# Gate/up phase of a Strassen AdaLN kernel: result and tail stores moved from the GpSimd queue to the SP queue, SP loads rescheduled per group, and the first output split placed later on ScalarE and VectorE

A Trainium2 kernel in raw Bass, reviewed for correctness before it was run.

## The reference

~~~python
import numpy as np
import jax
import jax.numpy as jnp
def _softmax(x, axis=-1):
    return jax.nn.softmax(x, axis=axis)
def _gelu(x):
    return jax.nn.gelu(x, approximate=True)
def _silu(x):
    return jax.nn.silu(x)
def _sigmoid(x):
    return jax.nn.sigmoid(x)
def _layernorm(x, axis=-1, eps=1e-05):
    m = jnp.mean(x, axis=axis, keepdims=True)
    v = jnp.var(x, axis=axis, keepdims=True)
    return (x - m) / jnp.sqrt(v + eps)
def _scatter_add(tgt, idx, src, axis=0):
    return tgt.at[idx].add(src)
def _segment_sum(src, seg, n):
    return jax.ops.segment_sum(src, seg, n)
kernel_name = 'mk_adaln_d1_jaxref_r4_dd7f69'
def setup_inputs(seed: int=0):
    np.random.seed(seed)
    _w = jnp.asarray
    def _L0_attn_setup():
        import jax, jax.numpy as jnp
        import numpy as np
        BH = 32
        BW = 32
        key = jax.random.key(seed)
        k1, k2, k3, k4 = jax.random.split(key, 4)
        B, S, K, N = (2, 512, 1024, 1024)
        data = jax.random.normal(k1, (B, S, K), dtype=jnp.float32)
        weight = jax.random.normal(k2, (N, K), dtype=jnp.float32) * 0.02
        bias = jax.random.normal(k3, (N,), dtype=jnp.float32) * 0.02
        Nb, Kb = (N // BH, K // BW)
        block_on = jax.random.uniform(k4, (Nb, Kb)) < 0.3
        mask = jnp.repeat(jnp.repeat(block_on, BH, axis=0), BW, axis=1).astype(jnp.int32)
        return {'data': data, 'mask': mask, 'weight': weight, 'bias': bias}
    _L0_attn_in = _L0_attn_setup()
    def _L0_ffn_setup():
        import jax, jax.numpy as jnp
        import numpy as np
        D_MODEL = 1024
        D_FF = 2752
        def _dequant_matmul(x, w_int, s):
            w = w_int.astype(jnp.float32) * s
            return x @ w.T
        key = jax.random.key(seed)
        ks = jax.random.split(key, 7)
        x = jax.random.normal(ks[0], (4, 512, D_MODEL), dtype=jnp.float32)
        gate_w = jax.random.randint(ks[1], (D_FF, D_MODEL), -128, 128, dtype=jnp.int32)
        up_w = jax.random.randint(ks[2], (D_FF, D_MODEL), -128, 128, dtype=jnp.int32)
        down_w = jax.random.randint(ks[3], (D_MODEL, D_FF), -128, 128, dtype=jnp.int32)
        gate_s = jax.random.uniform(ks[4], (D_FF, 1), dtype=jnp.float32) * 0.01
        up_s = jax.random.uniform(ks[5], (D_FF, 1), dtype=jnp.float32) * 0.01
        down_s = jax.random.uniform(ks[6], (D_MODEL, 1), dtype=jnp.float32) * 0.01
        return {'x': x, 'gate_w': gate_w, 'gate_s': gate_s, 'up_w': up_w, 'up_s': up_s, 'down_w': down_w, 'down_s': down_s}
    _L0_ffn_in = _L0_ffn_setup()
    _L0_c = _w((lambda *s: np.random.randn(*s).astype(np.float32) * 0.05)(1, 1024))
    _L0_wmod = _w((lambda *s: np.random.randn(*s).astype(np.float32) * 0.05)(1024, 6 * 1024) * 1024 ** (-0.5))
    _d = {'L0_attn_data': _L0_attn_in['data'], 'L0_attn_mask': _L0_attn_in['mask'], 'L0_attn_weight': _L0_attn_in['weight'], 'L0_attn_bias': _L0_attn_in['bias'], 'L0_ffn_gate_w': _L0_ffn_in['gate_w'], 'L0_ffn_gate_s': _L0_ffn_in['gate_s'], 'L0_ffn_up_w': _L0_ffn_in['up_w'], 'L0_ffn_up_s': _L0_ffn_in['up_s'], 'L0_ffn_down_w': _L0_ffn_in['down_w'], 'L0_ffn_down_s': _L0_ffn_in['down_s'], 'L0_c': _L0_c, 'L0_wmod': _L0_wmod}
    _x0 = _d['L0_attn_data']
    _d['L0_attn_data'] = jax.random.normal(jax.random.fold_in(jax.random.key(seed), 1), (1, 2048, 1024), dtype=_x0.dtype)
    del _x0
    return _d
def reference(L0_attn_data, L0_attn_mask, L0_attn_weight, L0_attn_bias, L0_ffn_gate_w, L0_ffn_gate_s, L0_ffn_up_w, L0_ffn_up_s, L0_ffn_down_w, L0_ffn_down_s, L0_c, L0_wmod):
    def _L0_attn_ref(data, mask, weight, bias):
        import jax, jax.numpy as jnp
        import numpy as np
        BH = 32
        BW = 32
        N, K = weight.shape
        Nb, Kb = (N // BH, K // BW)
        bm = mask.reshape(Nb, BH, Kb, BW).sum(axis=(1, 3)) > 0
        wb = weight.reshape(Nb, BH, Kb, BW) * bm[:, None, :, None].astype(weight.dtype)
        w = wb.reshape(N, K)
        out = jnp.einsum('bsk,nk->bsn', data, w) + bias
        return out
    def _L0_ffn_ref(x, gate_w, gate_s, up_w, up_s, down_w, down_s):
        import jax, jax.numpy as jnp
        import numpy as np
        D_MODEL = 1024
        D_FF = 2752
        def _dequant_matmul(x, w_int, s):
            w = w_int.astype(jnp.float32) * s
            return x @ w.T
        batch, seq_len, hidden = x.shape
        x_flat = x.reshape(-1, hidden).astype(jnp.float32)
        gate = _dequant_matmul(x_flat, gate_w, gate_s)
        up = _dequant_matmul(x_flat, up_w, up_s)
        h = jax.nn.silu(gate) * up
        out = _dequant_matmul(h, down_w, down_s)
        return out.astype(x.dtype).reshape(batch, seq_len, hidden)
    x = L0_attn_data
    mod = (_silu(L0_c) @ L0_wmod).reshape(L0_c.shape[0], 6, 1, -1)
    sa, ca, ga, sb, cb, gb = (mod[:, 0], mod[:, 1], mod[:, 2], mod[:, 3], mod[:, 4], mod[:, 5])
    ga = (2 * (ga >= 0) - 1) * jnp.maximum(jnp.abs(ga), 0.25)
    gb = (2 * (gb >= 0) - 1) * jnp.maximum(jnp.abs(gb), 0.25)
    h = _layernorm(x, axis=-1) * (1 + ca) + sa
    x = x + ga * _L0_attn_ref(h, L0_attn_mask, L0_attn_weight, L0_attn_bias)
    h = _layernorm(x, axis=-1) * (1 + cb) + sb
    x = x + gb * _L0_ffn_ref(h, L0_ffn_gate_w, L0_ffn_gate_s, L0_ffn_up_w, L0_ffn_up_s, L0_ffn_down_w, L0_ffn_down_s)
    return x
_drawn_inputs = setup_inputs
def setup_inputs(seed=0):
    import zlib
    import numpy as np
    out = dict(_drawn_inputs(seed))
    spreads = {}
    factors = {'L0_attn_bias': 7.937}
    for name, (base, spread) in spreads.items():
        noise = np.random.default_rng([zlib.crc32(name.encode()), seed]).standard_normal(out[name].shape)
        drawn = base * np.exp(spread * noise) if base else spread * noise
        out[name] = jnp.asarray(drawn.astype(out[name].dtype))
    for name, factor in factors.items():
        out[name] = (out[name] * factor).astype(out[name].dtype)
    return out
~~~

## The kernel before

This version passed the check below.

Parts that the change does not touch are left out, as marked.

~~~python
from contextlib import ExitStack
import concourse.bass as bass
from concourse import mybir
F32 = mybir.dt.float32
F16 = mybir.dt.float16
I32 = mybir.dt.int32
ALU = mybir.AluOpType
ACT = mybir.ActivationFunctionType
AXX = mybir.AxisListType.X
P = 128
EPS = 1e-5
GATE_FLOOR = 0.25
def adaln_kernel(nc, data, mask, weight, bias, gate_w, gate_s, up_w, up_s, down_w, down_s, c_in, wmod, out):
    T, D = data.shape[1], data.shape[2]
    F = gate_w.shape[0]
    Q = 32
    A = P // Q
    KT = D // P
    KA = D // A
    NT = T // P
    H = 512
    FT = F // P
    FL = F - FT * P
    FA = FT * Q
    assert FL == P // 2 and FT % 2 == 1 and D == 2 * H and KA == KT * Q and NT == 16 and FT == 21
    NB = D // Q
    LO = 2048.0
    W_MAX = 128.0
    SMALL = 232
    LAST = NT - 1
    NBLK = 2
    NJ = 4
    NC = 7
    HE = NC * 2 * H
    B11, B21, T1, B22, T3, T2, T4 = range(NC)
    A11, A12, S3, A22, S1, S2, S4 = range(NC)
    NPR = FT // 2
    ORDER = [A11, S3, A12, A22, S1, S2, S4]
    W11, W21, WT3, W22, WT1, WT2, WT4 = range(NC)
    F_FROM = [0, 8, 16]
    F_SIZE = [8, 8, 5]
    x_v = data.rearrange("o (n p) d -> (o n) p d", p=P)
    out_v = out.rearrange("o (n p) d -> (o n) p d", p=P)
    x1_d = nc.dram_tensor("x1_scratch", (NT, P, D), F32).ap()
    bc_d = nc.dram_tensor("combos_scratch", (2, P, HE), F16).ap()
    h2_d = nc.dram_tensor("h2_scratch", (NBLK * NJ, P, NPR * NC * 2 * P), F16).ap()
    h2_v = h2_d.rearrange("(b j) p (i m e) -> b i p j m e", b=NBLK, i=NPR, m=NC)
    hl_d = nc.dram_tensor("h2_left_scratch", (NBLK * NJ, P, 2, 3, P), F16).ap()
    hl_v = hl_d.rearrange("(b j) p h s t -> b h p j (s t)", b=NBLK)
    wd_d = nc.dram_tensor("down_scratch", (P, NC, 4, NPR, P), F16).ap()
    wl_d = nc.dram_tensor("down_left_scratch", (P, 2, 3, H), F16).ap()
# ... lines 52 to 58 left out
    with ExitStack() as ctx:
        ctx.enter_context(nc.allow_non_contiguous_dma(reason="the scales of the weights, once, 22 KB"))
        def sem(name):
            return ctx.enter_context(nc.semaphore(name))
        small = ctx.enter_context(nc.sbuf_tensor("small", [P, SMALL], F32))
        ident = ctx.enter_context(nc.sbuf_tensor("ident", [P, P], F32))[:, :]
        WORK = nc.sbuf_bytes_remaining // 64 * 64
        work = ctx.enter_context(nc.sbuf_tensor("work", [P, WORK // 4], F32))
# ... lines 67 to 72 left out
        SLOT_B = NC * H * 2
        O_BC0 = 0
        O_WC = O_BC0 + NJ * 2 * HE
        O_STG = O_WC + 3 * SLOT_B
        O_TRN = O_STG + 2 * 4 * D
        O_GBS = O_TRN + 4 * D
        O_X = O_GBS + 4 * D
        O_STAGE = O_X + 3 * 2 * HE
# ... lines 81 to 85 left out
        PLACE = [0, 1, 3, 2]
# ... lines 87 to 95 left out
        O_XT = o
        xt = [at(o + 4 * D * k, 4 * D) for k in range(2)]
        o += 2 * 4 * D
        O_XG = o
# ... lines 100 to 107 left out
        O_HF = o
# ... lines 109 to 112 left out
        O_GA = o
# ... lines 114 to 123 left out
        O_TRNB = O_X1 + SLOT_B
        trn_b = at(O_TRNB, 4 * D, I32)
        O_KEEP = O_TRNB + 4 * D
        O_S4 = O_KEEP + 8 * H
        out_s4 = at(O_S4, 4 * H, F16).rearrange("p (j m s t) -> p m s j t", j=NJ, m=1, s=2)
        O_SLICE = O_S4 + 4 * H
# ... lines 130 to 142 left out
        SLICE_GROUP = 3
        SLICE_W = 2 * NPR * D // 2
        HB = 2 * NPR * NC * 2 * P
        QL = 4 * (NT // 2) - 1
        HQ = H // 2
        O_H2 = [0, O_X + 3 * SLICE_W]
        O_WD = {W11: HB, W21: HB + SLICE_W, WT2: O_STG, WT1: O_SLICE, WT3: O_X, W22: O_X + SLICE_W, WT4: O_X + 2 * SLICE_W}
        h2i = [at(oh, HB, F16).rearrange("p (i m s t) -> p i m s t", i=NPR, m=NC, s=2) for oh in O_H2]
        O_HL = [O_STG + SLICE_W, O_H2[1] + HB]
        hli = [at(oh, 2 * 6 * P, F16).rearrange("p (h s t) -> p h s t", h=2, s=3) for oh in O_HL]
        wd = [at(O_WD[m], SLICE_W, F16).rearrange("p (q i d) -> p i q d", q=4, i=NPR) for m in range(NC)]
        O_WL = O_WC + SLOT_B
# ... lines 155 to 160 left out
        PIECE = KT * H
# ... lines 162 to 185 left out
        NF = FT + 1
# ... lines 187 to 206 left out
        pA = ctx.enter_context(nc.psum_tensor("pA", [P, 4, H], F32))
        pB = ctx.enter_context(nc.psum_tensor("pB", [P, 4, H], F32))
# ... lines 209 to 318 left out
        SUMMED = [1, 4, 5, 6, 7, 8, 9]
        ROWS = [0, 2, 3]
        TURNS = [0, 2, 1, 3, 4, 6, 5, 7]
        SK = 3
        GROUPS = [(c, b) for b in range(2) for c in range(SK)]
        GROUPS += [(c, b) for c in range(SK, FT - SK) for b in range(2)]
        GROUPS += [(c, b) for b in range(2) for c in range(FT - SK, FT)]
        NG = len(GROUPS)
        TAIL_BEFORE = {GROUPS.index((FT - 1, 0)): 0, NG - 2: 1}
        NWC = 4
        def last_group_of(c):
            return max(k for k, (cc, _) in enumerate(GROUPS) if cc == c)
        EARLY = 2 * SK
        UNITS = [("gu", c, g) for c in range(SK) for g in range(2)]
        DOWN = [("dnl", 0, 0)] + [("dn", d + 4 * h, f) for d in range(4) for f in range(len(F_SIZE)) for h in range(2)]
        NDN = len(DOWN)
        DOWN_FROM = 13
        turned_in = {}
        FREE = {4: 4, 5: 5, 6: 6}
        for k in range(NG):
            turned_in[k] = []
            for u in range(2 * SK, 2 * FT + 1):
                if k == (FREE[u // 2] if u // 2 in FREE else u - 6):
                    turned_in[k].append(len(UNITS))
                    UNITS.append(("gu", u // 2, u % 2) if u < 2 * FT else ("tail", FT, 0))
            if 0 <= k - DOWN_FROM < NDN:
                turned_in[k].append(len(UNITS))
                UNITS.append(DOWN[k - DOWN_FROM])
        slices_at = {}
        for k in range(KT):
            first = min(us[0] for g, us in turned_in.items() if us and g >= SLICE_GROUP + k - 1)
            slices_at.setdefault(first, []).append(k)
        DOWN_S_BEFORE = turned_in[SLICE_GROUP + KT + 1][0]
        NUNIT = len(UNITS)
        assert NUNIT == 2 * FT + 1 + NDN
        UNIT_INC = 16 * A
        def unit_count(u):
            n = 0
            for w in range(u % 2, u + 1, 2):
                n += 2 * UNIT_INC if UNITS[w][0] == "tail" else UNIT_INC
            return n
        def trn_of(u):
            return trn_b if u >= EARLY and u % 2 else trn_a
        dn_index = {u: n for n, u in enumerate(w for w in range(NUNIT) if UNITS[w][0] in ("dn", "dnl"))}
        TAIL_UNIT = [k[0] for k in UNITS].index("tail")
        def down_stores(n):
            return sum(0 if kind == "dn" and d < 4 else 2 if f == 2 else 1 for kind, d, f in DOWN[:n])
        OUTS = {"even": (A11, S3), "odd": (A12, A22, S1, S2, S4), "plain": (A12, A22)}
        STORES = {A11: (out_even, even_stored), A12: (out_a, a_stored), S1: (out_s12, s12_stored), S4: (out_s4, s4_stored)}
        HOME = {A11: A11, S3: A11, A12: A12, A22: A12, S1: S1, S2: S1, S4: S4}
        def kind_of(g):
            c = GROUPS[g][0]
            return "plain" if c == FT - 1 else ("even", "odd")[c % 2]
        def outs_until(g, m):
            return sum(len(OUTS[kind_of(i)]) for i in range(g)) + OUTS[kind_of(g)].index(m) + 1
        def stores_before(g, home, blk=None):
            return sum(1 + (kind_of(i) == "plain") for i in range(g)
                       if home in OUTS[kind_of(i)] and blk in (None, GROUPS[i][1]))
        def groups_before(g, kind):
            return sum(1 for i in range(g) if kind_of(i) == kind)
        def partner(g):
# ... lines 380 to 390 left out
        MID = {3: 0, 6: 1, 7: 3, 8: 5, 9: 6, **{t: t - 2 for t in range(10, NT + 1)}}
        END = {6: 2, 7: 4, 9: 7}
        SUMS_AT = {6: 1, 7: 3, 8: 5, 10: 7, **{t: t - 2 for t in range(11, LAST + 1, 2)}}
        NCONST = 13
# ... lines 395 to 410 left out
            bits = msum[:, NB * r:NB * (r + 1)].rearrange("p (b o) -> p b o", o=1).to_broadcast([P, NB, Q])
            eng.tensor_tensor(w, w, bits, ALU.mult).then_inc(masked, 1)
        def combos_of(t):
            j = t // 2
            return bc0[j] if j < NJ else bc1[j - NJ] if j - NJ >= 2 else stage
        def stored_pair(q):
            b, j = q // NJ, q % NJ
            return NJ * b + (PLACE[j] if b else j)
        last_five = [bank[2][:, 0:H // 2], bank[4][:, H // 2:H]]
        DOWN_ORDER = [1, 2, 6, 5, 7, 4, 3]
        def down_count(q, product):
            return NC * q + DOWN_ORDER.index(product) + 1
        RESULTS = [(0, 0), (1, 1), (1, 0), (0, 1)]
        def result_at(e):
            t, h = RESULTS[e % 4]
            return 2 * (e // 4) + t, h
        @block.sync
        def _(sp):
            def load_x(t):
                sp.dma_start(xt[par(t)], x_v[t]).then_inc(x_loaded[par(t)], 16)
            def load_piece(m):
# ... lines 432 to 441 left out
                dst = mp[m].rearrange("p (t n) -> p t n", t=KT)
                sp.dma_start(dst, mod_v[:, :, m * H:(m + 1) * H]).then_inc(piece_loaded[m], 16)
            def load_unit(u):
                kind, c, g = UNITS[u]
                s = u % 2
# ... lines 447 to 483 left out
            sp.wait_ge(w_turned, 2 * KT)
            sp.dma_start(gab, bias.rearrange("(o n) -> o n", o=1).to_broadcast([P, D])).then_inc(bias_loaded, 16)
            load_piece(8)
            load_piece(9)
            for s_in, s_col, r in ((gate_s, sgs, 0), (up_s, sus, P // 2)):
                for a in range(A):
                    src = s_in[FA * a:FA * (a + 1), :].rearrange("(c i) o -> i (c o)", i=Q)
                    sp.dma_start(s_col[Q * a:Q * (a + 1), 0:FT], src).then_inc(scales_loaded, 16)
                sp.dma_start(s_col[r:r + FL, FT:NF], s_in[FT * P:F, :]).then_inc(scales_loaded, 16)
            for t in range(1, NT + 1):
# ... lines 494 to 498 left out
                    wait_summed(sp, 8)
                if 8 <= t < 8 + EARLY:
                    load_unit(t - 8)
            for u in range(EARLY, EARLY + 2):
                load_unit(u)
            sp.wait_ge(attn_done, NT)
            for j in range(2):
                sp.wait_ge(stage_stored, 16 * (j + 1))
                sp.dma_start(bc1[j].rearrange("p m s e -> p (m s e)"), bc_d[j]).then_inc(bc1_loaded, 16)
            sp.wait_ge(lo_ready, NT)
            sp.wait_ge(hi_ready, NT)
            for u in range(EARLY + 2, NUNIT):
                if u == DOWN_S_BEFORE:
                    sp.wait_ge(slice_summed, KT - 1)
                    sp.dma_start(down_s_row, down_s.rearrange("n o -> o n").to_broadcast([P, D])).then_inc(down_s_loaded, 16)
                for k in slices_at.get(u, []):
                    if k >= 2:
                        sp.wait_ge(slice_summed, k - 1)
                    sp.dma_start(gb_slice[k % 2], mod_v[:, k, 5 * D:6 * D]).then_inc(slice_loaded[k % 2], 16)
                load_unit(u)
            last_of_blk = [GROUPS.index((FT - 1, b)) for b in range(2)]
            def wait_h2_stored(blk):
                for home, (_, stored) in STORES.items():
                    sp.wait_ge(stored, 16 * stores_before(last_of_blk[blk] + 1, home))
                sp.wait_ge(tail_stored, 32 * (blk + 1))
            def load_h2(q):
                if q >= 2:
                    sp.wait_ge(down_done, down_count(q - 2, 3))
                sp.dma_start(h2i[q % 2].rearrange("p i m s t -> p (i m s t)"), h2_d[stored_pair(q)])\
                  .then_inc(h2_loaded[q % 2], 16)
                sp.dma_start(hli[q % 2].rearrange("p h s t -> p (h s t)"),
                             hl_d[stored_pair(q)].rearrange("p h s t -> p (h s t)")).then_inc(h2_loaded[q % 2], 16)
            def load_wd(m):
                sp.dma_start(at(O_WD[m], SLICE_W, F16), wd_d[:, m].rearrange("p q i d -> p (q i d)")).then_inc(wd_loaded[m], 16)
            sp.wait_ge(p3_done, last_of_blk[0] + 1)
            sp.wait_ge(tail_done, 2)
            sp.wait_ge(unit_cast, NUNIT)
            wait_h2_stored(0)
            load_h2(0)
            sp.wait_ge(down_stored, 16 * down_stores(NDN))
            for m in (W11, W21, WT2):
                load_wd(m)
            sp.wait_ge(tail_ready, 4)
            load_wd(WT1)
            sp.dma_start(wl.rearrange("p c k d -> p (c k d)"), wl_d.rearrange("p c k d -> p (c k d)")).then_inc(wl_loaded, 16)
            sp.wait_ge(p3_done, NG)
            for m in (WT3, WT4, W22):
                load_wd(m)
            for k in range(2):
                sp.wait_ge(x1_stored[k], 16 * (NT - 4) // 2)
            sp.wait_ge(x1_late_stored, 16 * 4)
            def load_x1(e):
                if e >= 4:
                    sp.wait_ge(res_stored[e % 4], 16 * (e // 4))
                n, h = result_at(e)
                sp.dma_start(io[e % 4], x1_d[n, :, h * H:(h + 1) * H]).then_inc(x1_loaded[e % 4], 16)
            for e in range(4):
                load_x1(e)
            wait_h2_stored(1)
            load_h2(1)
            for e in range(QL + 1):
                n, h = result_at(e)
                if e == QL:
                    for part in range(2):
                        cs = slice(HQ * part, HQ * (part + 1))
                        sp.wait_ge(res_ready, e + 1 + part)
                        sp.dma_start(out_v[n, :, H * h + HQ * part:H * h + HQ * (part + 1)], io[e % 4][:, cs])\
# ... lines 566 to 577 left out
        def _(pool):
# ... lines 579 to 614 left out
            def sums(r):
# ... lines 616 to 621 left out
                if r > 3:
                    pool.wait_ge(lo_ready, r - 1)
                    pool.wait_ge(hi_ready, r - 1)
                pool.tensor_tensor(t3, b22, b12, ALU.subtract).then_inc(sums_ready, 1)
                pool.wait_ge(sums_ready, 4 * n + 1)
# ... lines 627 to 629 left out
                pool.wait_ge(sums_ready, 4 * n + 3)
                pool.wait_ge(hi_ready, r)
                pool.wait_ge(lo_ready, r)
                pool.tensor_tensor(b21, b21, t2, ALU.subtract).then_inc(sums_ready, 1)
            def pair_sums(c):
                w = wc[c % NWC]
                pool.wait_ge(unit_cast, UNITS.index(("gu", c, 1)) + 1)
                pool.tensor_tensor(w[:, S1], w[:, S3], w[:, A22], ALU.add).then_inc(pool_sum, 1)
                pool.wait_ge(pool_sum, 3 * c + 1)
                pool.tensor_tensor(w[:, S2], w[:, S1], w[:, A11], ALU.subtract).then_inc(pool_sum, 1)
                pool.tensor_tensor(w[:, S3], w[:, A11], w[:, S3], ALU.subtract).then_inc(pool_sum, 1)
                pool.wait_ge(pool_sum, 3 * c + 3)
                pool.tensor_tensor(w[:, S4], w[:, A12], w[:, S2], ALU.subtract).then_inc(pair_ready, 1)
            rstd_of(0, 2)
            rstd_of(0, 3)
            for t in range(NT + 1):
                if 6 <= t <= LAST - 2:
                    rstd_of(0, t + 2)
                if t in (12, 14):
                    pool.wait_ge(lo_ready, t - 2)
                    pool.wait_ge(hi_ready, t - 2)
                    pool.dma_start(bc_d[(t - 12) // 2], stage.rearrange("p m s e -> p (m s e)")).then_inc(stage_stored, 16)
                if t == 0:
# ... lines 653 to 664 left out
                if t <= LAST:
                    pool.dma_start(x1_d[t], x1_of(t)).then_inc(x1_late_stored if 2 <= t < 6 else x1_stored[par(t)], 16)
                if t in (1, 2, 3, 4):
                    rstd_of(0, t + 3)
                if t in (12, 14):
                    pair_sums((12, 14).index(t))
            def odd_sums(g):
                b, n, before = GROUPS[g][1], 3 * groups_before(g, "odd"), partner(g)
                pool.wait_ge(h2_lo, outs_until(before, S3))
                pool.wait_ge(prod2_ready, g + 1)
                pool.tensor_tensor(keep[b][1], keep[b][1], up[1], ALU.add).then_inc(s_ready, 1)
                pool.wait_ge(s_ready, n + 1)
                pool.tensor_tensor(keep[b][0], keep[b][1], keep[b][0], ALU.subtract).then_inc(s_ready, 1)
                pool.wait_ge(s_ready, n + 2)
                pool.tensor_tensor(gate[1], up[0], keep[b][0], ALU.subtract).then_inc(s_ready, 1)
            def store_outs(g, home):
                c, b = GROUPS[g]
                buf, stored = STORES[home]
                pool.wait_ge(h2_lo, outs_until(g, [m for m in OUTS[kind_of(g)] if HOME[m] == home][-1]))
                n = buf.shape[1]
                src = buf.rearrange("p m s j t -> p j m s t")
                if kind_of(g) == "plain":
                    for half in range(2):
                        pool.dma_start(hl_v[b, half][:, :, 0:2 * P], buf[:, half].rearrange("p s j t -> p j s t"))\
                            .then_inc(stored, 16)
                else:
                    at_ = ORDER.index(home)
                    pool.dma_start(h2_v[b, c // 2][:, :, at_:at_ + n], src).then_inc(stored, 16)
            def combine_down(u):
                kind, d, f = UNITS[u]
                pool.wait_ge(unit_cast, u + 1)
                n = sum(down_steps(w) for w in UNITS[UNITS.index(DOWN[0]):u] if w in DOWN)
                if kind == "dnl":
                    pool.tensor_tensor(dlast[:, D:D + H], dlast[:, 0:H], dlast[:, H:D], ALU.subtract).then_inc(down_combined, 1)
                    pool.wait_ge(down_combined, 1)
                    pool.dma_start(wl_d[:, 1].rearrange("p k d -> p (k d)"), dlast).then_inc(down_stored, 16)
                    return
                k = F_SIZE[f] // 2
                w = dcast[:, :, 0:k]
                pool.tensor_tensor(w[:, WT1], w[:, WT3], w[:, W11], ALU.subtract).then_inc(down_combined, 1)
                pool.wait_ge(down_combined, n + 1)
                pool.tensor_tensor(w[:, WT3], w[:, W22], w[:, WT3], ALU.subtract).then_inc(down_combined, 1)
                pool.tensor_tensor(w[:, WT2], w[:, W22], w[:, WT1], ALU.subtract).then_inc(down_combined, 1)
                pool.wait_ge(down_combined, n + 3)
                pool.tensor_tensor(w[:, WT4], w[:, W21], w[:, WT2], ALU.subtract).then_inc(down_combined, 1)
                if f == 2:
                    pool.tensor_tensor(dleft[:, 2], dleft[:, 0], dleft[:, 1], ALU.subtract).then_inc(down_combined, 1)
                pool.wait_ge(down_combined, n + down_steps(UNITS[u]))
                i = F_FROM[f] // 2
                pool.dma_start(wd_d[:, :, d - 4, i:i + k], w).then_inc(down_stored, 16)
                if f == 2:
                    pool.dma_start(wl_d[:, 0, :, P * (d - 4):P * (d - 3)], dleft).then_inc(down_stored, 16)
            def down_steps(unit):
                kind, d, f = unit
                return 1 if kind == "dnl" else 0 if d < 4 else 5 if f == 2 else 4
            def store_tail(blk, half):
                pool.wait_ge(tail_ready, 2 * blk + half + 1)
                pool.dma_start(hl_v[blk, half][:, :, 2 * P:3 * P], tail_out[half].rearrange("p (j t) -> p j t", j=NJ)).then_inc(tail_stored, 16)
            pool.wait_ge(lo_ready, LAST - 1)
            pair_sums(2)
            for g in range(NG + 1):
                if g in TAIL_BEFORE:
                    for half in range(2):
                        store_tail(TAIL_BEFORE[g], half)
                if g == 1:
                    sums(LAST)
                if g:
                    kind = kind_of(g - 1)
                    if kind == "odd":
                        odd_sums(g - 1)
                    store_outs(g - 1, A11 if kind == "even" else A12)
                    for u in turned_in[g - 1]:
                        if UNITS[u][0] == "dnl" or UNITS[u][0] == "dn" and UNITS[u][1] >= 4:
                            combine_down(u)
                    if kind == "odd":
                        store_outs(g - 1, S1)
                        store_outs(g - 1, S4)
                if g < NG:
                    for u in turned_in[g]:
                        if UNITS[u][0] == "gu" and UNITS[u][2] == 1:
                            pair_sums(UNITS[u][1])
        @block.scalar
        def _(act):
            act.wait_ge(consts_set, NCONST)
            act.wait_ge(c_loaded, 16)
            act.activation(csil, cvec, ACT.Silu).then_inc(silu_c_done, 1)
# ... lines 751 to 756 left out
            act.wait_ge(cols1_ready, 2)
            def shift_scale(dst, src, L):
                for c in range(KT):
                    last = act.activation(dst[:, c, :], src[:, c, :], ACT.Identity,
# ... lines 761 to 783 left out
            def second_input(r):
                act.wait_ge(t_done[1], r + 1)
                if r in (4, 5):
                    act.wait_ge(lo_ready, 2)
                elif r >= 6:
                    act.wait_ge(lo_ready, r if r % 2 == 0 else r - 1)
                shift_scale(hf_of(r)[par(r)].rearrange("p (c t) -> p c t", c=KT), z2T_c, 1).then_inc(hf_ready, 1)
            def hi_part(r):
                dst = combos_of(r)
                hf0, hf1 = hf_of(r)
                if r == 8:
                    act.wait_ge(z_done[1], 6)
                    act.wait_ge(x1_late_stored, 16 * 4)
                if r % 2 == 0:
                    act.wait_ge(hf_ready, r + 1)
# ... lines 799 to 802 left out
                    act.activation(dst[:, B11:B21 + 1, 0], hf0.rearrange("p (m e) -> p m e", m=2), ACT.Copy)\
                       .then_inc(hi_ready, 1)
                else:
                    act.wait_ge(sums_ready, 4 * (r // 2) + 4)
                    act.activation(dst[:, T1:B22 + 1, 0], hf1.rearrange("p (m e) -> p m e", m=2), ACT.Copy)
                    act.activation(dst[:, T3:T2 + 1, 0], tb_of(r).rearrange("p (m e) -> p m e", m=2), ACT.Copy)
                    act.activation(dst[:, T4, 0], hf0[:, H:2 * H], ACT.Copy).then_inc(hi_ready, 1)
            def cast_unit(u):
                kind, c, g = UNITS[u]
                act.wait_ge(unit_turned, u + 1)
                if kind == "gu":
                    if c == NWC - 1 and g == 0:
                        for k in range(2):
                            act.wait_ge(x1_stored[k], 16 * (NT - 4) // 2)
                        act.wait_ge(z_done[1], NT)
                    if c >= NWC and g == 0:
                        act.wait_ge(p3_done, last_group_of(c - NWC) + 1)
                    dst = wc[c % NWC][:, (A11, S3)[g]:(A11, S3)[g] + 2]
                    act.activation(dst.rearrange("p m c f -> p (m c f)"), trn_of(u), ACT.Copy).then_inc(unit_cast, 1)
                elif kind == "tail":
                    act.wait_ge(p3_done, last_group_of(c - NWC) + 1)
                    act.activation(wc[c % NWC][:, 0:2].rearrange("p m c f -> p (m c f)"), trn_of(u), ACT.Copy)\
                       .then_inc(unit_cast, 1)
                elif kind == "dn":
                    act.wait_ge(down_stored, 16 * down_stores(dn_index[u]))
                    n, far = F_SIZE[g], int(c >= 4)
                    src = trn_of(u)[:, 0:n * P].rearrange("p (c d) -> p c d", d=P)
# ... lines 830 to 832 left out
                    act.activation(dcast[:, 2 * far:2 * far + 2, 0:n // 2], src, ACT.Copy)\
                       .then_inc(unit_cast, 1)
                else:
                    act.wait_ge(gb_ready, 1)
                    act.activation(dlast[0:FL, 0:D], trn_of(u)[0:FL, :], ACT.Copy)
                    act.activation(dlast[FL:P, 0:D], trn_of(u)[FL:P, :], ACT.Copy, scale=1.0 / LO).then_inc(unit_cast, 1)
            evacuate(0)
            turn_out(2)
            evacuate(1)
            for t in range(2, NT + 1):
# ... lines 843 to 869 left out
                if 9 <= t < 9 + EARLY:
                    cast_unit(t - 9)
            def take(dst, src):
                return act.activation(dst, src, ACT.Copy)
            def hi_of(g, m):
                kind = kind_of(g)
                if m in (S1, S2, S4):
                    act.wait_ge(s_ready, 3 * groups_before(g, "odd") + (S1, S2, S4).index(m) + 1)
                elif m == S3:
                    act.wait_ge(s3_ready, groups_before(g, "even") + 1)
                else:
                    act.wait_ge((prod1_ready, prod2_ready)[m == A22], g + 1)
                home = HOME[m]
                buf, stored = STORES[home]
                if stores_before(g, home):
                    act.wait_ge(stored, 16 * stores_before(g, home))
                if m == S4 and g < SK:
                    act.wait_ge(lo_ready, NT)
                k = [x for x in ORDER if HOME[x] == home].index(m)
                act.activation(buf[:, k, 0], value_of(g, m).rearrange("p (j t) -> p j t", j=NJ), ACT.Copy,
                               scale=1.0 / LO).then_inc(h2_hi, 1)
            def silu_of(g, half):
                c, _ = GROUPS[g]
                act.wait_ge((gate1_ready, gate2_ready)[half], g + 1)
                act.activation(gate[half], gate[half], ACT.Silu, scale=sgs[:, c:c + 1])\
                   .then_inc((silu1_ready, silu2_ready)[half], 1)
            def tail_of(blk, half):
                n = 2 * blk + half
                lo_h, up_h = slice(0, FL), slice(FL, P)
                act.wait_ge(tail_done, n + 1)
                if n:
                    act.wait_ge(tail_ready, n)
                if n >= 2:
                    act.wait_ge(tail_stored, 16 * (n - 1))
                ps = tail_bank[half]
                act.activation(tail_silu[up_h], ps[lo_h], ACT.Silu, scale=sgs[lo_h, FT:NF]).then_inc(tail_silu_ready, 1)
                act.wait_ge(tail_prod_ready, n + 1)
                act.activation(tail_out[half][lo_h], ps[up_h], ACT.Copy, scale=1.0 / LO)
                act.activation(tail_out[half][up_h], ps[up_h], ACT.Copy, scale=1.0 / LO).then_inc(tail_hi_ready, 1)
            act.wait_ge(z_done[0], NT)
            act.wait_ge(xg_ready, NT)
            for g in range(NG + 1):
# ... lines 912 to 915 left out
                        tail_of(TAIL_BEFORE[g], half)
                if g < NG:
                    act.wait_ge(p1_done, g + 1)
                    if g:
                        act.wait_ge(up1_ready, g)
                        act.wait_ge(up2_ready, g)
                    take(snap1, run_bank[k]).then_inc(snap1_ready, 1)
                    if g == 0:
                        hi_part(LAST - 2)
                if g:
                    hi_of(g - 1, outs[0])
                if g == 2:
                    hi_part(LAST)
                if g:
                    silu_of(g - 1, 1)
                if g < NG:
                    act.wait_ge(p6_done, g + 1)
                    if g:
                        act.wait_ge(gate2_ready, g)
                    take(snap2, run_bank[k]).then_inc(snap2_ready, 1)
                    silu_of(g, 0)
                if g == 1:
                    second_input(LAST)
                if g:
                    hi_of(g - 1, outs[1])
                if g < NG:
                    act.wait_ge(p7_done, g + 1)
                    act.wait_ge(gate1_ready, g + 1)
                    take(snap3, run_bank[k]).then_inc(snap3_ready, 1)
                    if g == 0:
                        second_input(LAST - 1)
                        hi_part(LAST - 1)
                for m in outs[2:]:
                    hi_of(g - 1, m)
# ... lines 950 to 964 left out
        def _(pe):
# ... lines 966 to 998 left out
            def gate_row(v, dst):
                if v == 5:
                    pe.wait_ge(slice_summed, KT)
                else:
                    for h in range(2):
# ... lines 1004 to 1072 left out
            for t in range(2, NT + 1):
# ... lines 1074 to 1098 left out
                if t in END:
                    transpose(1, END[t])
            def product(ps, b, w, terms, first, done):
                n = len(terms)
                for i, (m, mv_) in enumerate(terms):
# ... lines 1104 to 1109 left out
            def third(g):
                c, b = GROUPS[g]
                pe.wait_ge(up2_ready, g + 1)
                product(five_bank[g % 2], b, wc[c % NWC], [(S4, B22)], False, p3_done)
            def tail(blk):
                pe.wait_ge(unit_cast, TAIL_UNIT + 1)
                w = wc[FT % NWC]
                if blk:
                    pe.wait_ge(tail_ready, 2)
                product(tail_bank[0], blk, w, [(0, B11), (1, B21)], True, tail_done)
                product(tail_bank[1], blk, w, [(0, B11), (0, T1), (1, B22)], True, tail_done)
            for g in range(NG):
# ... lines 1122 to 1126 left out
                if g == 0:
                    pe.wait_ge(lo_ready, 2 * NJ)
                    pe.wait_ge(hi_ready, 2 * NJ)
                    pe.wait_ge(pair_free, LAST - 2)
                if g == 1:
                    pe.wait_ge(pair_free, NT - 2)
                    pe.wait_ge(hT1_ready, NT)
                if g == SK:
                    pe.wait_ge(bc1_loaded, 32)
                    pe.wait_ge(lo_ready, NT)
                    pe.wait_ge(hi_ready, NT)
                if g >= 2:
# ... lines 1139 to 1201 left out
            NQ = NT // 2
# ... lines 1203 to 1248 left out
        def _(dve):
# ... lines 1250 to 1426 left out
            def sum_slice(k):
                dve.wait_ge(slice_loaded[k % 2], 16 * (k // 2 + 1))
                if k == 0:
                    dve.tensor_scalar(gbs, gb_slice[0], csil[:, 0:1], None, ALU.mult).then_inc(slice_summed, 1)
                else:
                    dve.wait_ge(slice_summed, k)
                    dve.scalar_tensor_tensor(out=gbs, in0=gb_slice[k % 2], scalar=csil[:, k:k + 1], in1=gbs,
                                             op0=ALU.mult, op1=ALU.add).then_inc(slice_summed, 1)
            def gate_b():
                dve.wait_ge(acc_used, 6)
                clamp_gate(gbs, gb_sign, rowp[1])
                dve.wait_ge(down_s_loaded, 16)
                dve.scalar_tensor_tensor(out=gbs, in0=gbs, scalar=i2, in1=down_s_row,
                                         op0=ALU.mult, op1=ALU.mult).then_inc(gb_ready, 1)
# ... lines 1441 to 1493 left out
            def times(g, half):
                c, b = GROUPS[g]
                dst = up[half]
                if kind_of(g) == "even":
                    dst = keep[b][half]
                    earlier = [i for i in range(g) if kind_of(i) == "odd" and GROUPS[i][1] == b]
                    if earlier:
                        dve.wait_ge(h2_lo, outs_until(earlier[-1], S4))
                    elif b:
                        dve.wait_ge(t_done[1], NT)
                dve.wait_ge((silu1_ready, silu2_ready)[half], g + 1)
                dve.wait_ge((up1_ready, up2_ready)[half], g + 1)
                dve.scalar_tensor_tensor(out=dst, in0=up[half], scalar=sus[:, c:c + 1], in1=gate[half],
                                         op0=ALU.mult, op1=ALU.mult).then_inc((prod1_ready, prod2_ready)[half], 1)
            def lo_of(g, m):
                dve.wait_ge(h2_hi, outs_until(g, m))
                buf = STORES[HOME[m]][0]
                k = [x for x in ORDER if HOME[x] == HOME[m]].index(m)
                dve.scalar_tensor_tensor(out=buf[:, k, 1], in0=buf[:, k, 0], scalar=-LO,
                                         in1=value_of(g, m).rearrange("p (j t) -> p j t", j=NJ),
                                         op0=ALU.mult, op1=ALU.add).then_inc(h2_lo, 1)
            def wait_read(g, half):
                if kind_of(g - 1) == "even":
                    dve.wait_ge((prod1_ready, prod2_ready)[half], g)
                    return
                dve.wait_ge(h2_lo, outs_until(g - 1, (A12, A22)[half]))
                if kind_of(g - 1) == "odd":
                    dve.wait_ge(s_ready, 3 * groups_before(g - 1, "odd") + (3, 1)[half])
            def tail_of(blk, half):
                n = 2 * blk + half
                lo_h, up_h = slice(0, FL), slice(FL, P)
# ... lines 1525 to 1529 left out
                dve.scalar_tensor_tensor(out=tail_out[half][up_h], in0=tail_out[half][up_h], scalar=-LO, in1=ps[up_h],
                                         op0=ALU.mult, op1=ALU.add).then_inc(tail_ready, 1)
            for g in range(NG + 1):
                k = g % 2
                kind = kind_of(g - 1) if g else None
                outs = OUTS[kind] if g else ()
                if g in TAIL_BEFORE:
                    for half in range(2):
                        tail_of(TAIL_BEFORE[g], half)
                if g:
                    lo_of(g - 1, outs[0])
                    dve.wait_ge(p3_done, g)
                    dve.wait_ge(snap2_ready, g)
                    if g >= 2:
                        dve.wait_ge(prod2_ready, g - 1)
                        if kind_of(g - 2) != "plain":
                            dve.wait_ge(h2_lo, outs_until(g - 2, OUTS[kind_of(g - 2)][-1]))
                    hi_plus(gate[1], five_bank[(g - 1) % 2], snap2).then_inc(gate2_ready, 1)
                if g < NG:
                    dve.wait_ge(p2_done, g + 1)
# ... lines 1550 to 1563 left out
                        b = GROUPS[g - 1][1]
                        dve.wait_ge(prod1_ready, g)
                        dve.wait_ge(prod2_ready, g)
                        dve.tensor_tensor(gate[1], keep[b][0], keep[b][1], ALU.subtract).then_inc(s3_ready, 1)
                if g and g < NG:
                    for u in turned_in[g]:
                        if u not in dn_index:
                            turn_unit(u)
                if g:
                    lo_of(g - 1, outs[1])
                if g < NG:
                    dve.wait_ge(p5_done, g + 1)
                    dve.wait_ge(snap3_ready, g + 1)
                    if g:
                        wait_read(g, 1)
                    hi_plus(up[1], five_bank[k], snap3).then_inc(up2_ready, 1)
                if len(outs) > 2:
                    lo_of(g - 1, outs[2])
                if g < NG:
# ... lines 1583 to 1661 left out
_INS = ['L0_attn_data', 'L0_attn_mask', 'L0_attn_weight', 'L0_attn_bias', 'L0_ffn_gate_w', 'L0_ffn_gate_s',
        'L0_ffn_up_w', 'L0_ffn_up_s', 'L0_ffn_down_w', 'L0_ffn_down_s', 'L0_c', 'L0_wmod']
def kernel(**inputs):
# ... lines 1665 to 1669 left out
    for name in _INS:
        a = np.ascontiguousarray(inputs[name])
        arrays[f"in_{name}"] = a
        args.append(nc.dram_tensor(f"in_{name}", a.shape, mybir.dt.from_np(a.dtype), kind="ExternalInput").ap())
    shape = np.asarray(inputs['L0_attn_data']).shape
    out = nc.dram_tensor("out_0", shape, F32, kind="ExternalOutput").ap()
# ... lines 1676 to 1679 left out
~~~

## The change

The stores of the split h2 results and of the tail rows leave the GpSimd queue, so that GpSimd only does its sums and the down-weight combinations. The SP queue now walks the same 43 trips as ScalarE, VectorE and GpSimd. In its trips it issues the weight loads whose staging buffer has just been freed, the stores of the previous group, the modulation slices and the prefetches for the down projection. ScalarE and VectorE handle the first output of a group next to the second, so the snapshots, gates and silus at the start of a trip are no longer held up by it.

~~~diff
--- before.py
+++ after.py
@@ -343,13 +343,8 @@
                     UNITS.append(("gu", u // 2, u % 2) if u < 2 * FT else ("tail", FT, 0))
             if 0 <= k - DOWN_FROM < NDN:
                 turned_in[k].append(len(UNITS))
                 UNITS.append(DOWN[k - DOWN_FROM])
-        slices_at = {}
-        for k in range(KT):
-            first = min(us[0] for g, us in turned_in.items() if us and g >= SLICE_GROUP + k - 1)
-            slices_at.setdefault(first, []).append(k)
-        DOWN_S_BEFORE = turned_in[SLICE_GROUP + KT + 1][0]
         NUNIT = len(UNITS)
         assert NUNIT == 2 * FT + 1 + NDN
         UNIT_INC = 16 * A
         def unit_count(u):
@@ -416,8 +411,24 @@
         def stored_pair(q):
             b, j = q // NJ, q % NJ
             return NJ * b + (PLACE[j] if b else j)
         last_five = [bank[2][:, 0:H // 2], bank[4][:, H // 2:H]]
+        def store_outs(sp, g, home):
+            c, b = GROUPS[g]
+            buf, stored = STORES[home]
+            sp.wait_ge(h2_lo, outs_until(g, [m for m in OUTS[kind_of(g)] if HOME[m] == home][-1]))
+            n = buf.shape[1]
+            src = buf.rearrange("p m s j t -> p j m s t")
+            if kind_of(g) == "plain":
+                for half in range(2):
+                    sp.dma_start(hl_v[b, half][:, :, 0:2 * P], buf[:, half].rearrange("p s j t -> p j s t"))\
+                        .then_inc(stored, 16)
+            else:
+                at_ = ORDER.index(home)
+                sp.dma_start(h2_v[b, c // 2][:, :, at_:at_ + n], src).then_inc(stored, 16)
+        def store_tail(sp, blk, half):
+            sp.wait_ge(tail_ready, 2 * blk + half + 1)
+            sp.dma_start(hl_v[blk, half][:, :, 2 * P:3 * P], tail_out[half].rearrange("p (j t) -> p j t", j=NJ)).then_inc(tail_stored, 16)
         DOWN_ORDER = [1, 2, 6, 5, 7, 4, 3]
         def down_count(q, product):
             return NC * q + DOWN_ORDER.index(product) + 1
         RESULTS = [(0, 0), (1, 1), (1, 0), (0, 1)]
@@ -504,19 +515,8 @@
             sp.wait_ge(attn_done, NT)
             for j in range(2):
                 sp.wait_ge(stage_stored, 16 * (j + 1))
                 sp.dma_start(bc1[j].rearrange("p m s e -> p (m s e)"), bc_d[j]).then_inc(bc1_loaded, 16)
-            sp.wait_ge(lo_ready, NT)
-            sp.wait_ge(hi_ready, NT)
-            for u in range(EARLY + 2, NUNIT):
-                if u == DOWN_S_BEFORE:
-                    sp.wait_ge(slice_summed, KT - 1)
-                    sp.dma_start(down_s_row, down_s.rearrange("n o -> o n").to_broadcast([P, D])).then_inc(down_s_loaded, 16)
-                for k in slices_at.get(u, []):
-                    if k >= 2:
-                        sp.wait_ge(slice_summed, k - 1)
-                    sp.dma_start(gb_slice[k % 2], mod_v[:, k, 5 * D:6 * D]).then_inc(slice_loaded[k % 2], 16)
-                load_unit(u)
             last_of_blk = [GROUPS.index((FT - 1, b)) for b in range(2)]
             def wait_h2_stored(blk):
                 for home, (_, stored) in STORES.items():
                     sp.wait_ge(stored, 16 * stores_before(last_of_blk[blk] + 1, home))
@@ -529,32 +529,62 @@
                 sp.dma_start(hli[q % 2].rearrange("p h s t -> p (h s t)"),
                              hl_d[stored_pair(q)].rearrange("p h s t -> p (h s t)")).then_inc(h2_loaded[q % 2], 16)
             def load_wd(m):
                 sp.dma_start(at(O_WD[m], SLICE_W, F16), wd_d[:, m].rearrange("p q i d -> p (q i d)")).then_inc(wd_loaded[m], 16)
-            sp.wait_ge(p3_done, last_of_blk[0] + 1)
-            sp.wait_ge(tail_done, 2)
-            sp.wait_ge(unit_cast, NUNIT)
-            wait_h2_stored(0)
-            load_h2(0)
-            sp.wait_ge(down_stored, 16 * down_stores(NDN))
-            for m in (W11, W21, WT2):
-                load_wd(m)
-            sp.wait_ge(tail_ready, 4)
-            load_wd(WT1)
-            sp.dma_start(wl.rearrange("p c k d -> p (c k d)"), wl_d.rearrange("p c k d -> p (c k d)")).then_inc(wl_loaded, 16)
-            sp.wait_ge(p3_done, NG)
-            for m in (WT3, WT4, W22):
-                load_wd(m)
-            for k in range(2):
-                sp.wait_ge(x1_stored[k], 16 * (NT - 4) // 2)
-            sp.wait_ge(x1_late_stored, 16 * 4)
             def load_x1(e):
                 if e >= 4:
                     sp.wait_ge(res_stored[e % 4], 16 * (e // 4))
                 n, h = result_at(e)
                 sp.dma_start(io[e % 4], x1_d[n, :, h * H:(h + 1) * H]).then_inc(x1_loaded[e % 4], 16)
-            for e in range(4):
-                load_x1(e)
+            group_of = {u: g for g, us in turned_in.items() for u in us}
+            for g in range(NG + 1):
+                k = g - SLICE_GROUP + 1
+                if 2 <= k < KT:
+                    sp.wait_ge(slice_summed, k - 1)
+                    sp.dma_start(gb_slice[k % 2], mod_v[:, k, 5 * D:6 * D]).then_inc(slice_loaded[k % 2], 16)
+                elif k == KT:
+                    sp.wait_ge(slice_summed, KT - 1)
+                    sp.dma_start(down_s_row, down_s.rearrange("n o -> o n").to_broadcast([P, D])).then_inc(down_s_loaded, 16)
+                if g in TAIL_BEFORE:
+                    for half in range(2):
+                        store_tail(sp, TAIL_BEFORE[g], half)
+                loads = [u for u in range(EARLY + 2, NUNIT) if g < NG and group_of[u - 2] == g]
+                for u in loads[:1]:
+                    load_unit(u)
+                if g:
+                    store_outs(sp, g - 1, A11 if kind_of(g - 1) == "even" else A12)
+                if g and kind_of(g - 1) == "odd":
+                    store_outs(sp, g - 1, S1)
+                for u in loads[1:]:
+                    load_unit(u)
+                if g and kind_of(g - 1) == "odd":
+                    store_outs(sp, g - 1, S4)
+                if g == SLICE_GROUP - 1:
+                    sp.wait_ge(lo_ready, NT)
+                    sp.wait_ge(hi_ready, NT)
+                    for k in range(2):
+                        sp.dma_start(gb_slice[k % 2], mod_v[:, k, 5 * D:6 * D]).then_inc(slice_loaded[k % 2], 16)
+                if g == last_of_blk[0] + 1:
+                    sp.wait_ge(p3_done, last_of_blk[0] + 1)
+                    sp.wait_ge(tail_done, 2)
+                    sp.wait_ge(unit_cast, NUNIT)
+                    wait_h2_stored(0)
+                    load_h2(0)
+                    sp.wait_ge(down_stored, 16 * down_stores(NDN))
+                    for m in (W11, W21, WT2):
+                        load_wd(m)
+                if g == NG - 1:
+                    sp.wait_ge(tail_ready, 4)
+                    load_wd(WT1)
+                    sp.dma_start(wl.rearrange("p c k d -> p (c k d)"), wl_d.rearrange("p c k d -> p (c k d)")).then_inc(wl_loaded, 16)
+                    sp.wait_ge(p3_done, NG)
+                    for m in (WT3, WT4, W22):
+                        load_wd(m)
+                    for k in range(2):
+                        sp.wait_ge(x1_stored[k], 16 * (NT - 4) // 2)
+                    sp.wait_ge(x1_late_stored, 16 * 4)
+                    for e in range(4):
+                        load_x1(e)
             wait_h2_stored(1)
             load_h2(1)
             for e in range(QL + 1):
                 n, h = result_at(e)
@@ -676,21 +706,8 @@
                 pool.wait_ge(s_ready, n + 1)
                 pool.tensor_tensor(keep[b][0], keep[b][1], keep[b][0], ALU.subtract).then_inc(s_ready, 1)
                 pool.wait_ge(s_ready, n + 2)
                 pool.tensor_tensor(gate[1], up[0], keep[b][0], ALU.subtract).then_inc(s_ready, 1)
-            def store_outs(g, home):
-                c, b = GROUPS[g]
-                buf, stored = STORES[home]
-                pool.wait_ge(h2_lo, outs_until(g, [m for m in OUTS[kind_of(g)] if HOME[m] == home][-1]))
-                n = buf.shape[1]
-                src = buf.rearrange("p m s j t -> p j m s t")
-                if kind_of(g) == "plain":
-                    for half in range(2):
-                        pool.dma_start(hl_v[b, half][:, :, 0:2 * P], buf[:, half].rearrange("p s j t -> p j s t"))\
-                            .then_inc(stored, 16)
-                else:
-                    at_ = ORDER.index(home)
-                    pool.dma_start(h2_v[b, c // 2][:, :, at_:at_ + n], src).then_inc(stored, 16)
             def combine_down(u):
                 kind, d, f = UNITS[u]
                 pool.wait_ge(unit_cast, u + 1)
                 n = sum(down_steps(w) for w in UNITS[UNITS.index(DOWN[0]):u] if w in DOWN)
@@ -716,30 +733,19 @@
                     pool.dma_start(wl_d[:, 0, :, P * (d - 4):P * (d - 3)], dleft).then_inc(down_stored, 16)
             def down_steps(unit):
                 kind, d, f = unit
                 return 1 if kind == "dnl" else 0 if d < 4 else 5 if f == 2 else 4
-            def store_tail(blk, half):
-                pool.wait_ge(tail_ready, 2 * blk + half + 1)
-                pool.dma_start(hl_v[blk, half][:, :, 2 * P:3 * P], tail_out[half].rearrange("p (j t) -> p j t", j=NJ)).then_inc(tail_stored, 16)
             pool.wait_ge(lo_ready, LAST - 1)
             pair_sums(2)
             for g in range(NG + 1):
-                if g in TAIL_BEFORE:
-                    for half in range(2):
-                        store_tail(TAIL_BEFORE[g], half)
                 if g == 1:
                     sums(LAST)
                 if g:
-                    kind = kind_of(g - 1)
-                    if kind == "odd":
+                    if kind_of(g - 1) == "odd":
                         odd_sums(g - 1)
-                    store_outs(g - 1, A11 if kind == "even" else A12)
                     for u in turned_in[g - 1]:
                         if UNITS[u][0] == "dnl" or UNITS[u][0] == "dn" and UNITS[u][1] >= 4:
                             combine_down(u)
-                    if kind == "odd":
-                        store_outs(g - 1, S1)
-                        store_outs(g - 1, S4)
                 if g < NG:
                     for u in turned_in[g]:
                         if UNITS[u][0] == "gu" and UNITS[u][2] == 1:
                             pair_sums(UNITS[u][1])
@@ -921,10 +927,8 @@
                         act.wait_ge(up2_ready, g)
                     take(snap1, run_bank[k]).then_inc(snap1_ready, 1)
                     if g == 0:
                         hi_part(LAST - 2)
-                if g:
-                    hi_of(g - 1, outs[0])
                 if g == 2:
                     hi_part(LAST)
                 if g:
                     silu_of(g - 1, 1)
@@ -936,8 +940,9 @@
                     silu_of(g, 0)
                 if g == 1:
                     second_input(LAST)
                 if g:
+                    hi_of(g - 1, outs[0])
                     hi_of(g - 1, outs[1])
                 if g < NG:
                     act.wait_ge(p7_done, g + 1)
                     act.wait_ge(gate1_ready, g + 1)
@@ -1536,9 +1541,8 @@
                 if g in TAIL_BEFORE:
                     for half in range(2):
                         tail_of(TAIL_BEFORE[g], half)
                 if g:
-                    lo_of(g - 1, outs[0])
                     dve.wait_ge(p3_done, g)
                     dve.wait_ge(snap2_ready, g)
                     if g >= 2:
                         dve.wait_ge(prod2_ready, g - 1)
@@ -1569,8 +1573,9 @@
                     for u in turned_in[g]:
                         if u not in dn_index:
                             turn_unit(u)
                 if g:
+                    lo_of(g - 1, outs[0])
                     lo_of(g - 1, outs[1])
                 if g < NG:
                     dve.wait_ge(p5_done, g + 1)
                     dve.wait_ge(snap3_ready, g + 1)
~~~

## The check

The check is the build for the chip, then a run in the instruction-level simulator with its race detector on. The run must end, and the outputs must be finite and agree with the reference within bounds. The ways it can end:

A. it passes
B. a data race: two accesses to the same memory (SBUF, PSUM or DRAM) that nothing orders, a PSUM bank conflict among them
C. a semaphore race: a wait that different increments can meet, or an increment or clear that is not ordered with a wait and can change what the wait sees
D. deadlock or hang: instructions wait on each other for ever, whether the build finds the cycle, the simulator stops, or the run times out
E. NaN or inf turns up in an output or on the way
F. wrong values: finite, but they differ from the reference by more than the check allows
G. a read of memory that was never written or still holds another tile's data, or an access out of bounds
H. the build refuses the kernel: no space, an operand or instruction that the hardware rules do not allow, or a check of the builder such as low-precision accumulation
I. the chip stops the program with an error

## The review, before the run

**SP order and deadlock (largest risk).** SP is in order, and it now carries both loads that VectorE needs and stores that ScalarE needs.
- NG = 42, NUNIT = 68, and `last_of_blk` = [38, 41]. `turned_in` is 0:[6], 1:[7], 4:[8,9], 5:[10,11], 6:[12,13], 8:[14] … 12:[18], 13:[19,20] … 36:[65,66], 37:[67].
- `group_of[u - 2] == g` issues loads 8 and 9 in trips 0 and 1, 10 and 11 in trip 4, 14 and 15 in trip 6, 19 in trip 11, 20 in trip 12 and 67 in trip 36. Each unit from 8 to 67 is loaded once, in order, and at least one trip before VectorE turns it.
- The stores of trip g wait for `h2_lo` of group g-1, which VectorE raises in its trip g. `hi_of(g, m)` needs stores of groups below g, which SP issues in trips up to g. No edge points forward.
- Slices 0 and 1 go out at the end of trip 2, after `lo_ready` and `hi_ready` reach NT. `hi_of(1, S4)` already needs `lo_ready` NT, so that wait adds no cycle. Slices 2 to 7 go in trips 4 to 9 and wait for `slice_summed` 1 to 6. `down_s_row` goes in trip 10 behind 7. This fits a sum of slice k in trip 3+k.
- The block at trip 39 follows `store_outs(38, A12)` and the tail stores of trip 38, so `wait_h2_stored(0)` waits only for DMAs already issued. The last down store comes from GpSimd trip 38.
- The block at trip 41 waits for `p3_done` 42, which needs `up2_ready` of group 41. ScalarE's trips 41 and 42 need stores of groups up to 40, all issued before that block.

**Moved `hi_of` and `lo_of` of `outs[0]` (least trusted place).** VectorE would wait on itself if `wait_read(g, 0)` ran before the new `lo_of`. It guards `up[0]`, the Winograd result U3 − P4. That needs `snap3`, which ScalarE takes after both `hi_of` calls. The overwrite therefore belongs after `hi_plus(up[1], …)`, below the new position, although those lines are hidden.
- Nothing between the old and new positions changes the value. `times(g-1, 1)` writes half 1, the S3 step writes `gate[1]`, and GpSimd's `odd_sums` touches `keep` and `gate[1]` but only reads `up`.
- The counts keep the order of `OUTS`, so `outs_until` still matches `h2_hi` and `h2_lo`.

**Ordering lost with GpSimd.** The `stored` semaphores no longer carry GpSimd's history to SP. Other chains replace it.
- `odd_sums` reaches SP through `s_ready`, `h2_hi` and `h2_lo`.
- `pair_sums` reaches it through `pair_ready` and `p3_done`.
- `combine_down` reaches it through `down_stored`, which is waited on before W11.
- `gate[1]` is rewritten only after `h2_lo` of group g-2, so GpSimd running ahead is safe.

**Semaphores.**
- Each `stored` wait equals all stores issued so far on that home, with plain groups counted twice.
- `tail_stored >= 16` for n = 2 asks for less than the 32 that the two block-0 tail stores add. The passing version had the same pattern on one queue. Page "DMA: Bandwidth & Descriptors" of the Trainium skill warns about two DMAs sharing a semaphore. Both transfers have the same shape, so the engine split is equal, but the move to a hardware queue leaves some doubt.

**Memory.** The prefetches keep their old waits and gain `h2_lo` waits. Loading unit 8 earlier reuses the staging slot of unit 6 by parity. The output buffers are guarded by `stored` as before.

**Build and numerics.** The access patterns are those GpSimd used, fp16 to fp16 without a cast, with 128 partitions outermost. Rebinding `k` inside the loop comes after its use. The arithmetic is unchanged.

Chances: A 77%, B 5%, C 5%, D 7%, E 0.5%, F 1%, G 1%, H 3%, I 0.5%.
Forecast: A

## The result

The version passed the check. It also gave the right result on a Trainium2 chip.

## Which parts matter

Each of these was run through the same check:

- the change without its part at lines 555 to 722 (from `for e in range(4):`) of the kernel before: failed with a data race ("RaceCondition: Single-core race (core 0) / WRITE(work) without proper synchronization with prior op READ(work) which is PE instruction #632, but this WRITE is only synchronized with PE instructions through #622. The current op is SDMA packets on HWDGE queue of SP (qSPDynamicHW) engines 0,1,2,3,4,5,6,7,8,9,10,11,12,13,14,15 (#88 on engine 0). / Prior Instruction I-3553 :  PE Matmult out=[dt.float32@pA_set:[[2048, 128], [1, 512]]] in=[dt.float16@work_set+512:[[105696, 128], [7168, 4], [1, 128]], dt.float16@work_set+28672:[[105696, 128], [1, 128]]] start_te")

## Why

The change turns SP into one in-order stream of 43 trips. It holds because every wait in a trip is met by work that does not need a later SP instruction.

**Loads.** With NG = 42 and NUNIT = 68, `group_of[u - 2] == g` issues units 8 to 67 once each, in order. Units 10 and 11 go out in trip 4 and are turned in trip 5. Unit 67 goes out in trip 36 and is turned in trip 37. An offset of zero would have put each load in the trip that consumes it, and the second of two loads behind stores of that trip (not run).

**Stores.** SP trip g waits for `h2_lo` of group g-1. VectorE raises it after ScalarE's `hi_of(g - 1, …)`, which waits for `16 * stores_before(g - 1, home)`. Those stores belong to groups up to g-2 and were issued by SP trip g-1. In the stream, holder precedes waiter.

**Prefetch blocks.** At `g == last_of_blk[0] + 1`, which is trip 39, the stores of group 38 and the tail stores of trip 38 stand earlier in SP's code, so `wait_h2_stored(0)` can be met. Placed before `store_outs` of that trip, it would have waited for a store behind it (not run). At trip 41, `sp.wait_ge(p3_done, NG)` needs PE to finish group 41, which needs no store of group 41.

**Reused memory.** The run without lines 555 to 722 leaves out SP's new loop but keeps the removal of the old waits. SP then goes from the `bc1` loads to `for e in range(4):` and `load_x1(e)`. `wait_h2_stored(1)` comes next and could not be met, because the calls on GpSimd are gone too. So the reported SP write is most likely one of those `load_x1` loads.

The PE read it races with has an operand at fp16 offset 28672. That is byte 57344 = `NJ * 2 * HE`, the value of `O_WC`, so it is a weight slot; its other operand lies in the first combos. In the full change the loads stand behind `p3_done` NG, `x1_stored` and `x1_late_stored`. The place of `io` is in lines left out, so the exact overlap is an inference.

**First output moved.** `hi_of(g - 1, outs[0])` and `lo_of(g - 1, outs[0])` move together and still come first in `OUTS`, so `outs_until` keeps its meaning. `wait_read(g, 0)` waits on VectorE's own `lo_of` for the odd and plain kinds. It must stand after that line, or VectorE would wait for itself. Its call is left out; the passing run shows that the order is right.

**Slices.** `lo_ready` and `hi_ready` at NT used to stand before unit 8. They now guard slices 0 and 1 at the end of trip 2. Units 8 and 9 no longer wait there, and the pass shows that they did not need to.

`act.wait_ge(tail_stored, 16 * (n - 1))` at n = 2 asks for 16 after two stores of 16 each were issued. The version before had the same wait and also passed. No run separates the reordering on ScalarE and VectorE from the move of the stores.

## On a chip

The version also gave the right result on a Trainium2 chip, so what stays open is timing that those runs did not meet. The Trainium skill's page "DMA: Bandwidth & Descriptors" says that two DMAs in flight on one semaphore can fill a count together; for the two block-0 tail stores on `tail_stored`, ScalarE has before the wait at n = 2 already waited, in `hi_of(38, A12)`, for the A12 store of group 37, which SP issues behind both.

## The review in hindsight

The forecast was right. What decided it was the count of `turned_in` by trip together with the check that each SP wait is met by instructions already issued; this closed the deadlock at trips 2, 39 and 41 with numbers. The review also saw that the move of `lo_of` rests on where `wait_read(g, 0)` stands, named the hidden lines, and argued the place from `snap3`.

One part was thin. "The prefetches keep their old waits and gain `h2_lo` waits" covers the reuse of weight and combos memory in one sentence. The run with a part left out fails exactly there, with an SP write racing a PE read. Naming `sp.wait_ge(p3_done, NG)` in front of `load_x1(e)`, and giving byte offsets for `O_H2`, `O_WD` and `O_WC`, would have backed the claim with lines, although the place of `io` is left out.

## What to carry to other kernels

When stores move to a queue that also issues loads, write that queue out trip by trip and check that every wait is met by something earlier in it, or by an engine that needs nothing later from it. When prefetches into reused memory are folded into a loop, check that each old wait still stands in front of its load: without the new loop and its waits, the run shown here ended in a data race between SP and PE. Where several DMAs in flight share a semaphore, a count below the total of all of them does not show which one has landed, and a DMA issued later can help fill the count; the skill's DMA page advises one semaphore per in-flight slot.
